# A change to a kernel

A Trainium2 kernel in raw Bass. Each change is traced through the code before it is run; then its result is given, and at the end why.

## The inputs

From the reference program:

~~~python
kernel_name = 'mk_macaron_d2_jaxref_r8_1c71b8'
~~~

The reference program's inputs, by name, type and shape:

~~~text
L0_attn_x: float32 [4, 512, 128]
L0_attn_wq: float32 [128, 128]
L0_attn_bq: float32 [128]
L0_attn_wk: float32 [128, 128]
L0_attn_bk: float32 [128]
L0_attn_wv: float32 [128, 128]
L0_attn_bv: float32 [128]
L0_attn_wo: float32 [128, 128]
L0_attn_bo: float32 [128]
L0_attn_rot_cos: float32 [512, 4]
L0_attn_rot_sin: float32 [512, 4]
L0_ffn_k0: bool [256, 512]
L0_ffn_k1: bool [512, 512]
L0_ffn_k2: bool [512, 128]
L0_ffn_s0: float32 []
L0_ffn_s1: float32 []
L0_ffn_s2: float32 []
L1_attn_W_write: float32 [128, 128]
L1_attn_W_read: float32 [128, 128]
L1_attn_W_beta: float32 [8, 128]
L1_attn_decay: float32 [8]
L1_ffn_Wqkv: float32 [6, 128, 3072]
L1_ffn_q_scale: float32 [6, 64]
L1_ffn_k_scale: float32 [6, 64]
L1_ffn_Wo: float32 [6, 1024, 128]
L1_ffn_ln_g: float32 [6, 128]
L1_ffn_ln_b: float32 [6, 128]
L1_ffn_W1: float32 [6, 128, 682]
L1_ffn_b1: float32 [6, 682]
L1_ffn_W2: float32 [6, 341, 128]
L1_ffn_b2: float32 [6, 128]
~~~

## The kernel

This version passes the check below. Parts that the changes do not touch are left out, as marked.

~~~python
from contextlib import ExitStack
import numpy as np
import concourse.bass as bass
from concourse import mybir
P = 128
F32 = mybir.dt.float32
BF16 = mybir.dt.bfloat16
U8 = mybir.dt.uint8
I32 = mybir.dt.int32
ALU = mybir.AluOpType
ACT = mybir.ActivationFunctionType
AXX = mybir.AxisListType.X
BATCH, SEQ, DIM = 4, 512, 128
# ... lines 14 to 17 left out
DEPTH, HEADS, DH, WIN = 6, 16, 64, 32
INNER = HEADS * DH
PAIRS = HEADS // 2
HALF = DH // 2
WINS = P // WIN
KEYS = 2 * WIN
HALO = WIN
# ... lines 25 to 36 left out
NORMS = 2 * HEADS + TILES
# ... lines 38 to 51 left out
class Step:
    def __init__(self, run, i, k):
        self.k, self.run, self.i = k, run, i
        self.T, self.A, self.B, self.C, self.D = [self.tile(age) for age in range(5)]
        self.chain, self.chain_before = self.chain_at(k), self.chain_at(k - 1)
        self.y, self.cen, self.bc, self.gate, self.up, self.down = [self.rows(at) for at in range(7, 13)]
    def tile(self, age):
        return Tile(self.run, self.i, self.k - age) if 0 <= self.k - age < TOTAL else None
    def rows(self, at):
# ... lines 61 to 87 left out
        step(Step(run, 0, k))
    with eng.Fori(0, 2) as i:
        for k in range(HEAD_STEPS, HEAD_STEPS + PERIOD):
            step(Step(run, i, k))
    for k in range(HEAD_STEPS + 2 * PERIOD, ALL_STEPS):
        step(Step(run, 0, k))
def spread(ap, axis, shape):
    return ap.unsqueeze(axis).broadcast_to(shape)
class Semaphores:
    def __init__(self, nc, ctx, stage):
        self.nc, self.ctx, self.stage, self.held = nc, ctx, stage, {}
    def __call__(self, name):
        if name not in self.held:
            self.held[name] = self.ctx.enter_context(self.nc.semaphore(f"{self.stage}_{name}"))
# ... lines 102 to 108 stand in the diff
    final_chain = Step(run, 0, TOTAL + 4).chain
    ctx = ExitStack()
    with ctx:
        def sb(name, shape, dt=F32):
            return ctx.enter_context(nc.sbuf_tensor(f"{tag}_{name}", shape, dt))
        def ps(name, shape):
            return ctx.enter_context(nc.psum_tensor(f"{tag}_{name}", shape, F32))
        w_qk = sb("w_qk", [P, 2, 2 * INNER])
        w_vT = sb("w_vT", [P, PAIRS, DIM])
        w_o = sb("w_o", [P, PAIRS, DIM])
        w_vo = sb("w_vo", [P, 2, 2, PAIRS, DIM])
        w_1 = sb("w_1", [P, 2, 2 * FFB, P])
        w_2 = sb("w_2", [P, 2, FFB, DIM])
        vec = sb("vec", [P, 2, VEC])
        b_h = sb("b_h", [P, 2, 2 * FFB])
        qk_scale = sb("qk_scale", [P, 2, DEPTH, DH])
        rot = sb("rot", [P, 2, 2, TILES, DH])
        rot_l = sb("rot_l", [P, 2, 2, 2, TILES, DH])
# ... lines 127 to 135 left out
        qT = sb("qT", [P, PAIRS, P])
        kT = sb("kT", [P, PAIRS, HALO + SEQ])
        x_tok = sb("x_tok", [P, TILES, 2, DIM])
        probs = sb("probs", [P, HEADS, KEYS])
        neg_max = sb("neg_max", [P, HEADS])
        row_sum = sb("row_sum", [P, HEADS])
        row_inv = sb("row_inv", [P, HEADS])
        pT = sb("pT", [P, 2, HEADS, WIN])
        px = sb("px", [P, 2, WINS, HEADS, WIN])
# ... lines 145 to 167 left out
        ps_t, ps_s = ps_w[:, 0:2, :], ps_w[:, 2:4, :]
        ps_y = ps("ps_y", [P, 512])
        ps_f = ps("ps_f", [P, 512])
        ps_heads = ps_s[:, :, :].rearrange("p a (h k) -> p (a h) k", k=KEYS)
# ... lines 172 to 227 left out
        def _(pe):
            def project(T, which, done):
                for c in range(2):
                    cols = slice(which * INNER + c * 512, which * INNER + (c + 1) * 512)
                    last = nc.tensor.matmul(ps_qk[:, c, :], Z[:, T.col:T.col + P], w_qk[:, T.parity, cols],
                                            start=True, stop=True)
                last.then_inc(done, 1)
            def turn(B, which, done):
                for p in range(PAIRS):
                    last = nc.tensor.transpose(ps_t[:, p // 4, (p % 4) * P:(p % 4 + 1) * P],
                                               qk[:, B.odd, which, p * P:(p + 1) * P], ident[:])
                last.then_inc(done, 1)
            def tokens(B):
                for half in range(2):
                    at = B.col - WIN * (1 - half)
# ... lines 243 to 252 stand in the diff
                        for h in range(2):
                            rows = slice(DH * h, DH * h + DH)
                            last = nc.tensor.matmul(
                                ps_heads[w * WIN:(w + 1) * WIN, h * PAIRS + p, :],
                                qT[rows, p, w * WIN:(w + 1) * WIN], kT[rows, p, col:col + KEYS],
                                start=False, stop=True, skip_group_check=True)
                last.then_inc(pe_s, 1)
            def gather(C):
                for half in range(2):
                    for w in range(WINS):
                        rows = slice(w * WIN, (w + 1) * WIN)
                        last = nc.tensor.matmul(ps_w[:, w, :], x_tok[rows, C.t, half, :],
                                                pT[rows, half].rearrange("p h q -> p (h q)"),
                                                start=half == 0, stop=half == 1)
                last.then_inc(pe_px, 1)
            def output(D, pairs):
                for p in pairs:
                    for h in range(2):
                        last = nc.tensor.matmul(
                            ps_y[:, D.t * P:(D.t + 1) * P].rearrange("p (w q) -> p w q", q=WIN),
                            w_vo[:, D.parity, h, p, :], px[:, D.odd, :, 2 * p + h, :],
                            start=p == 0 and h == 0, stop=p == PAIRS - 1 and h == 1, skip_group_check=True)
                return last
            def merge(layer, parity, quarter):
# ... lines 277 to 280 left out
                rows = slice(DH * (quarter % 2), DH * (quarter % 2) + DH)
                for j in range(4):
                    p = quarter // 2 * 4 + j
                    last = nc.tensor.matmul(ps_f[:, j * P:(j + 1) * P], w_vT[rows, p, :], w_o[rows, p, :],
                                            start=True, stop=True, skip_group_check=True)
# ... lines 286 to 309 left out
            def place_1(s):
# ... lines 311 to 315 left out
                if s.bias():
                    layer, parity = s.bias()
                    pe.wait_ge(w2_in[parity], (layer - parity) * 24 + 48)
                    for i in range(2 * FFB):
                        last = nc.tensor.matmul(ps_f[:, i:i + 1], w_1[:, parity, i, :], vec[:, parity, 1:2],
                                                start=True, stop=True, skip_group_check=True)
                    last.then_inc(pe_bias, 1)
                if s.cen:
# ... lines 324 to 328 left out
                    nc.tensor.matmul(ps_f[:], centre[:], Z[:, s.cen.col:s.cen.col + SEQ], start=True,
# ... lines 330 to 336 left out
            def place_2(s):
# ... lines 338 to 342 left out
                if s.cen:
                    pe.wait_ge(act_cen, s.cen.m + 1)
                    for t in range(TILES):
                        last = nc.tensor.matmul(ps_f[:, t:t + 1], xn_sq[:, t * P:(t + 1) * P], mean_col[:],
                                                start=True, stop=True, skip_group_check=True)
# ... lines 348 to 365 left out
            def broadcast(s):
# ... lines 367 to 371 left out
                for t in range(TILES):
                    last = nc.tensor.transpose(ps_f[:, t * P:(t + 1) * P], rstd[:, t:t + 1].broadcast_to([P, P]), ident[:])
# ... lines 374 to 382 left out
            def step(s):
# ... lines 384 to 426 left out
                if D:
                    output(D, range(last_pairs, PAIRS)).then_inc(pe_y, 1)
# ... lines 429 to 434 left out
            def finish(f, prev):
                pe.wait_ge(dve_y, f.m + 1)
                nc.tensor.matmul(ps_w[:, 0, :], centre[:], Z[:, f.col:f.col + SEQ], start=True, stop=True).then_inc(pe_cen, 1)
                pe.wait_ge(act_cen, f.m + 1)
                for t in range(TILES):
                    last = nc.tensor.matmul(ps_w[:, 1, t:t + 1], xn_sq[:, t * P:(t + 1) * P], mean_col[:],
                                            start=True, stop=True, skip_group_check=True)
# ... lines 442 to 447 left out
                for t in range(TILES):
                    last = nc.tensor.transpose(ps_w[:, 2, t * P:(t + 1) * P], rstd[:, t:t + 1].broadcast_to([P, P]), ident[:])
# ... lines 450 to 465 left out
        def _(act):
# ... lines 467 to 471 left out
            def gathered(C, half):
                pair = slice(2 - 2 * half, 4 - 2 * half)
# ... lines 474 to 567 left out
        def _(dve):
            lower, upper = slice(0, 64), slice(64, P)
# ... lines 570 to 579 left out
            def rotate_cos(T, which):
# ... lines 581 to 583 left out
                cos = spread(rot_l[:, T.parity, which, 0, T.t, :], 1, [P, HEADS, DH])
                nc.vector.tensor_tensor(turned[:, which, 0, :].rearrange("p (h d) -> p h d", d=DH),
                                        flat(ps_qk[:]).rearrange("p (h d) -> p h d", d=DH), cos, ALU.mult)
            def rotate_sin(T, which):
                swapped = flat(ps_qk[:]).rearrange("p (h two d) -> p h two d", two=2, d=HALF)[:, :, ::-1, :]
                sin = spread(rot_l[:, T.parity, which, 1, T.t, :].rearrange("p (two d) -> p two d", two=2),
                             1, [P, HEADS, 2, HALF])
                nc.vector.tensor_tensor(turned[:, which, 1, :].rearrange("p (h two d) -> p h two d", two=2, d=HALF),
                                        swapped, sin, ALU.mult).then_inc(dve_turn, 1)
            def sum_squares(T, which):
                nc.vector.reduce_sum(sumsq[:, which * HEADS:(which + 1) * HEADS, 0], squares[:, which, :]
                                     .rearrange("p (h d) -> p h d", d=DH), AXX).then_inc(dve_ss, 1)
            def residual(f, D):
                dve.wait_ge(pe_y, D.n + 1)
                for half, at in ((lower, f.col), (upper, f.col + 1)):
                    rows = Z[half, at:at + SEQ]
                    last = nc.vector.tensor_tensor(rows, ps_y[half, :], rows, ALU.add)
                last.then_inc(dve_y, 1)
            def feed(f):
                dve.wait_ge(pe_down, f.m + 1)
                for half, at in ((lower, f.col), (upper, f.col + 1)):
                    rows = Z[half, at:at + SEQ]
                    last = nc.vector.scalar_tensor_tensor(rows, ps_f[half, :], vec[half, f.parity, VEC - 1:VEC], rows,
# ... lines 607 to 625 left out
            def step(s):
# ... lines 627 to 631 left out
                if C:
                    dve.wait_ge(act_exp, C.n + 1)
                    nc.vector.reduce_sum(row_sum[:], probs[:], AXX).then_inc(dve_sum, 1)
# ... lines 635 to 664 left out
                if s.cen:
                    f = s.cen
                    dve.wait_ge(pe_var, f.m + 1)
                    nc.vector.tensor_scalar(sumsq[:, 2 * HEADS:NORMS, 0], ps_f[:, 0:TILES], EPS, 0.5,
# ... lines 669 to 671 left out
                if s.chain is not None:
# ... lines 673 to 678 left out
                    nc.vector.tensor_reduce(floor[:], sumsq[:], AXX, ALU.max).then_inc(dve_floor, 1)
                if B:
                    dve.wait_ge(pe_s, B.n + 1)
                    nc.vector.tensor_reduce(neg_max[:], ps_heads, AXX, ALU.max, negate=True).then_inc(dve_max, 1)
                if B:
# ... lines 684 to 687 left out
                    nc.vector.tensor_tensor(probs[:].rearrange("p (c h) k -> p h c k", h=2), by_half(ps_heads),
                                            by_half(spread(neg_max[:], 2, [P, HEADS, KEYS])),
# ... lines 690 to 698 left out
            def finish(f, prev):
                dve.wait_ge(pe_var, f.m + 1)
                nc.vector.tensor_scalar(sumsq[:, 2 * HEADS:NORMS, 0], ps_w[:, 1, 0:TILES], EPS, 0.5,
# ... lines 702 to 704 left out
                nc.vector.tensor_reduce(floor[:], sumsq[:], AXX, ALU.max).then_inc(dve_floor, 1)
# ... lines 706 to 722 left out
        def _(pool):
            def fold_scale(layer, parity):
                for which in range(2):
                    scale = qk_scale[:, which, bass.ds(layer, 1), :].rearrange("p a d -> p (a d)")
                    nc.gpsimd.tensor_tensor(rot_l[:, parity, which, 0, :, :], rot[:, which, 0, :, :],
                                            spread(scale, 1, [P, TILES, DH]), ALU.mult)
                    for d in range(2):
                        here = slice(d * HALF, (d + 1) * HALF)
                        there = slice((1 - d) * HALF, (2 - d) * HALF)
                        last = nc.gpsimd.tensor_tensor(rot_l[:, parity, which, 1, :, here], rot[:, which, 1, :, here],
                                                       spread(scale[:, there], 1, [P, TILES, HALF]), ALU.mult)
# ... lines 734 to 740 left out
            def invert_roots(chain, bc):
                pool.wait_ge(act_guess, chain + 1)
                y = bits[:].bitcast(F32)
                for k in range(NEWTONS):
# ... lines 745 to 753 left out
                    if bc and k == NEWTONS - 1:
                        rows = slice(2 * HEADS, NORMS)
                        nc.gpsimd.tensor_tensor(rstd[:], newton[:, rows], y[:, rows], ALU.mult).then_inc(pool_rstd, 1)
# ... lines 757 to 761 left out
            def normalise(A, which):
                pool.wait_ge(pool_add, A.n * 2 + which + 1)
                heads = qk[:, A.odd, which, :].rearrange("p (h d) -> p h d", d=DH)
                inv = inv_norm[:, which * HEADS:(which + 1) * HEADS]
                nc.gpsimd.tensor_tensor(heads, heads, spread(inv, 2, [P, HEADS, DH]), ALU.mult).then_inc(pool_qk, 1)
            def step(s):
# ... lines 768 to 770 left out
                if C:
                    pool.wait_ge(dve_inv, C.n + 1)
                    nc.gpsimd.tensor_tensor(probs[:], probs[:], spread(row_inv[:], 2, [P, HEADS, KEYS]),
# ... lines 774 to 790 left out
def rotary_tables():
    half = np.arange(0, DH, 2, dtype=np.float32)
    inv_freq = (1.0 / np.power(np.float32(10000.0), half / DH)).astype(np.float32)
    t = np.arange(SEQ, dtype=np.float32)
    freqs = (t[:, None] * inv_freq[None, :]).astype(np.float32).astype(np.float64)
    base = ((half + 0.4 * DH) / (1.4 * DH)).astype(np.float64)
    scale = base[None, :] ** ((t[:, None] - SEQ // 2) / (WIN // 2)).astype(np.float64)
    both = lambda a, b: np.concatenate([a, b], -1)
    cos, sin = np.cos(freqs), np.sin(freqs)
    rows = []
    for s in (16.0 * scale, 1.0 / scale):
        rows.append([both(cos * s, cos * s), both(-sin * s, sin * s)])
    rows = np.array(rows).astype(np.float32)
    rows = rows.reshape(2, 2, TILES, P, DH).transpose(3, 0, 1, 2, 4)
    return np.ascontiguousarray(rows.reshape(P, -1))
def window_mask():
    row = np.arange(P)
# ... lines 808 to 837 left out
def layer_norm(nc, run, sem, src, dst, consts, shifted=False, fetch=()):
    tag, base = f"n{run}", run * BATCH
    ident, centre, mean_col, eps = consts["ident"], consts["centre"], consts["mean_col"], consts["eps"]
    with ExitStack() as ctx:
        def sb(name, shape):
            return ctx.enter_context(nc.sbuf_tensor(f"{tag}_{name}", shape, F32))
# ... lines 844 to 856 left out
        def _(pe):
            def centred(b):
                nc.tensor.matmul(ps[:, b, :], centre[:], src[:, cols[b]], start=True, stop=True).then_inc(pe_cen, 1)
# ... lines 860 to 880 left out
        def _(act):
# ... lines 882 to 884 left out
            def root(b):
                act.wait_ge(pe_var, base + b + 1)
                nc.scalar.activation(std[:, b, :], ps_v[:, b, 0:TILES], ACT.Sqrt, bias=eps[:, 0:1]).then_inc(act_std, 1)
# ... lines 888 to 924 left out
def sign_ffn(nc, run, sem, XT, xn, signs, prepare=None):
    tag = f"f{run}"
    w0, w1, w2, s_use = [signs[n] for n in ("w0", "w1", "w2", "s_use")]
    with ExitStack() as ctx:
        def sb(name, shape, dt=F32):
            return ctx.enter_context(nc.sbuf_tensor(f"{tag}_{name}", shape, dt))
        h0, h1 = sb("h0", [P, 2, BLK, SEQ]), sb("h1", [P, 2, BLK, SEQ])
        ps = ctx.enter_context(nc.psum_tensor(f"{tag}_ps", [P, 8, SEQ], F32))
        diff, ready, ready_1 = sem("diff"), sem("ready"), sem("ready_1")
# ... lines 934 to 936 left out
        def _(pe):
# ... lines 938 to 944 left out
            pe.wait_ge(ready, 3)
# ... lines 946 to 967 left out
        def _(act):
# ... lines 969 to 973 left out
            act.wait_ge(ready, 3)
# ... lines 975 to 984 left out
        def _(dve):
            if run == 0:
# ... lines 987 to 989 left out
                nc.vector.tensor_scalar(s_use[:, 0:2], s_in[:, 0:2], 2.0, None, ALU.mult).then_inc(ready, 1)
                nc.vector.tensor_scalar(s_use[:, 2:3], s_in[:, 2:3], 0.5, None, ALU.mult).then_inc(ready, 1)
                dve.wait_ge(diff, 1)
                nc.vector.tensor_scalar(w0[:], w0[:], 2.0, None, ALU.mult).then_inc(ready, 1)
# ... lines 994 to 997 left out
            dve.wait_ge(ready, 3)
# ... lines 999 to 1006 left out
    return dict(k0=sb("f_k0", [P, 2, FF0], U8), k1=sb("f_k1", [P, BLK, FF0], U8), k2=sb("f_k2", [P, BLK, DIM], U8),
                s=sb("f_s", [P, 3]), w0=sb("f_w0", [P, FF0]), w1=sb("f_w1", [P, BLK, FF0]), w2=sb("f_w2", [P, BLK, DIM]),
                s_use=sb("f_s_use", [P, 3]))
# ... lines 1010 to 1026 left out
    return dict(w_in=sb("m_w_in", [P, 2, DIM]), cs=sb("m_cs", [P, 2, D0 // 2]), b_in=sb("m_b_in", [P, 2, 2 * GROUPS]),
                turn=sb("m_turn", [P, 4]), w_v=sb("m_w_v", [P, DIM]), b_v=sb("m_b_v", [P, 1]), w_o=sb("m_w_o", [P, DIM]),
                b_o=sb("m_b_o", [P, 1]), w_r=sb("m_w_r", [P, 2, GROUPS, 32]), b_r=sb("m_b_r", [P, 2, GROUPS]),
                prod=sb("m_prod", [P, 4, 2 * GROUPS, D0 // 2]), shifted=sb("m_shifted", [P, 2 * GROUPS]))
def mixed_prepare(nc, sem, mixed):
    w_in, cs, w_r, b_r, prod, turn = [mixed[n] for n in ("w_in", "cs", "w_r", "b_r", "prod", "turn")]
    products, rotated, biased, ready = [sem(n) for n in ("products", "rotated", "biased", "prepared")]
    def on_vector(dve):
# ... lines 1035 to 1052 left out
        nc.vector.tensor_scalar(w_r[:, 0, :, :], w_r[:, 0, :, :], root, None, ALU.mult).then_inc(ready, 1)
        dve.wait_ge(biased, 1)
        nc.vector.tensor_scalar(b_r[:, 0, :], b_r[:, 0, :], root, None, ALU.mult).then_inc(ready, 1)
        nc.vector.tensor_scalar(b_r[:, 1, :], b_r[:, 1, :], turn[:, 3:4], None, ALU.add).then_inc(ready, 1)
        dve.wait_ge(ready, 3)
    return on_vector
def mixed_attention(nc, tag, XT, xn, consts, mixed):
    ident = consts["ident"]
    w_v, b_v, w_o, b_o, w_r, b_r = [mixed[n] for n in ("w_v", "b_v", "w_o", "b_o", "w_r", "b_r")]
    with ExitStack() as ctx:
        def sb(name, shape, dt=F32):
            return ctx.enter_context(nc.sbuf_tensor(f"{tag}_{name}", shape, dt))
# ... lines 1065 to 1090 left out
        def _(pe):
# ... lines 1092 to 1106 left out
            def scores(s, n, which):
# ... lines 1108 to 1110 left out
                rows = pair_rows(i)[which]
# ... lines 1112 to 1117 left out
            for s in range(MIX_STEPS):
# ... lines 1119 to 1139 left out
                if 0 <= m < UNITS * KB:
# ... lines 1141 to 1146 left out
                    for r in range(QUADS):
                        k = 2 * m + (1 if r < 2 else 0)
                        last = nc.tensor.matmul(ps[32 * r:32 * r + D0 + 1, O_BANK, queries],
                                                V[:, u // J0, QUADS * (u % J0) + r, a, :], pT[:, k % 6, r % 2, queries],
                                                start=a == 0 and half == 0, stop=a == KB - 1,
                                                skip_group_check=True)
# ... lines 1153 to 1198 left out
        def _(dve):
# ... lines 1200 to 1210 left out
            for s in range(MIX_STEPS):
                if s < PAIR_STEPS:
                    u, i = divmod(s, QPAIRS)
                    for r in (2 * (i % 2), 2 * (i % 2) + 1):
                        dve.wait_ge(pe_ring, n + 1)
                        nc.vector.tensor_reduce(neg_max[:, u % 2, i // 2, 32 * r + D0:32 * r + D0 + 1], ps[:, n % RING, :],
                                                AXX, ALU.max, negate=True).then_inc(dve_ring, 1)
# ... lines 1218 to 1255 left out
def mixed_weights(i):
    A = lambda n: np.asarray(i[f"L0_attn_{n}"])
    rows = lambda v: np.broadcast_to(v.reshape(1, -1), (P, v.size))
# ... lines 1259 to 1261 left out
    both = lambda at: np.concatenate([part(A("bq"), at), part(A("bk"), at)], 1)
    of = lambda t: np.where(head[:, 0] > 0, t[d // 2 % (D0 // 2)], np.float32(0))
# ... lines 1264 to 1278 left out
CH, HD = 64, 8
# ... lines 1280 to 1296 left out
    at = USES.index(name)
# ... lines 1298 to 1302 left out
def place(product, quarter):
# ... lines 1304 to 1335 left out
def delta_memory(nc, tag, XT, xn, consts, weights):
    ident = consts["ident"]
    d_w, d_tab, fetched = weights
    with ExitStack() as ctx:
        def sb(name, shape, dt=F32):
            return ctx.enter_context(nc.sbuf_tensor(f"{tag}_{name}", shape, dt))
        def sem(name):
            return ctx.enter_context(nc.semaphore(f"{tag}_{name}"))
        tab, at = {}, 0
# ... lines 1345 to 1354 left out
        at = HD * CH + 2 * CH
# ... lines 1356 to 1361 left out
        sums, rinv = sb("sums", [P, NT * HD]), sb("rinv", [P, NT * HD])
# ... lines 1363 to 1375 left out
        X = sb("X", [P, TILES, HD, SUB])
        XTs = sb("XTs", [P, 2, SEQ])
        U = sb("U", [P, TILES, HD * DD + DD])
        S = sb("S", [P, 2, 2, HQ, SUB])
# ... lines 1380 to 1397 left out
        def _(pe):
# ... lines 1399 to 1412 left out
            def turn_reads(b):
# ... lines 1414 to 1421 left out
                for q in range(2):
                    for t in range(TILES):
                        last = nc.tensor.transpose(ps[:, 4 + q, t * P:(t + 1) * P],
                                                   rk_pad[:, b * TILES + t, q * HQ:(q + 1) * HQ, :].rearrange("p h d -> p (h d)"),
                                                   ident[:])
                last.then_inc(pe_rk, 1)
            def turn_writes(b):
                pe.wait_ge(act_rk, b + 1)
                pe.wait_ge(cleared, 4)
                for t in range(TILES):
                    for q in range(2):
                        last = nc.tensor.transpose(ps[:, 6 + t // 2, (t % 2) * 256 + q * P:(t % 2) * 256 + (q + 1) * P],
                                                   rkT[:, q, b, t * P:(t + 1) * P], ident[:])
                last.then_inc(pe_wk, 1)
            def values(b):
                for t in range(TILES):
                    n = b * TILES + t
                    last = nc.tensor.matmul(ps[:, 4, t * P:(t + 1) * P], xn[:, n * P:(n + 1) * P], w_v,
                                            start=True, stop=True, skip_group_check=True)
# ... lines 1441 to 1445 left out
            def gram_turned(b, t, q):
                for hr in range(HQ):
                    for c in range(2):
                        at = t * P + c * CH
                        last = nc.tensor.matmul(ps[CH * c:CH * c + CH, 4 + hr, (q * TILES + t) * CH:(q * TILES + t + 1) * CH],
                                                keys(b, q, hr, at, CH), keys_beta(b, q, hr, at, CH),
                                                start=True, stop=True, skip_group_check=True)
                return last
            def gram_blocks(b, t, q):
                for hr in range(HQ):
                    for a in range(4):
                        at, col = t * P + a * SUB, (q * TILES + t) * SUB
                        last = nc.tensor.matmul(ps[group(a), 4 + hr, col:col + SUB],
                                                keys_beta(b, q, hr, at, SUB), keys(b, q, hr, at, SUB),
                                                start=True, stop=True, skip_group_check=True)
                return last
            def gram_reads(b, t, q):
                for hr in range(HQ):
                    for c in range(2):
                        at = t * P + c * CH
                        last = nc.tensor.matmul(ps[CH * c:CH * c + CH, 4 + hr, (q * TILES + t) * CH:(q * TILES + t + 1) * CH],
                                                keys(b, q, hr, at, CH), rkT[group(hr), q, b, 1 + at:1 + at + CH],
                                                start=True, stop=True, skip_group_check=True)
                return last
            def first_half(b, t, q):
                for hr in range(HQ):
                    h = q * HQ + hr
                    for c in range(2):
                        g = group(2 * c)
                        last = nc.tensor.matmul(bank(b, "X1", t // 2)[g, (t % 2 * HD + h) * SUB:(t % 2 * HD + h + 1) * SUB],
                                                TT[g, b % 2, hr, q, t, :], R[g, b * TILES + t, h, :],
                                                start=True, stop=True, skip_group_check=True)
                return last
            def coupling(b, t, q):
                for hr in range(HQ):
                    h = q * HQ + hr
                    for c in range(2):
                        src, dst = group(2 * c), group(2 * c + 1)
                        last = nc.tensor.matmul(bank(b, "Y2", t // 2)[dst, (t % 2 * HD + h) * SUB:(t % 2 * HD + h + 1) * SUB],
                                                N_T[src, b % 2, hr, q, t, SUB:2 * SUB], X[src, t, h, :],
                                                start=True, stop=True, skip_group_check=True)
                return last
            def second_half(b, t, q):
                for hr in range(HQ):
                    h = q * HQ + hr
                    for c in range(2):
                        g = group(2 * c + 1)
                        last = nc.tensor.matmul(bank(b, "X2", t // 2)[g, (t % 2 * HD + h) * SUB:(t % 2 * HD + h + 1) * SUB],
                                                TT[g, b % 2, hr, q, t, :], Y[g, t, h, :],
                                                start=True, stop=True, skip_group_check=True)
# ... lines 1496 to 1541 left out
            def turn_solution(b):
# ... lines 1543 to 1545 left out
                for q in range(2):
                    for t in range(TILES):
                        last = nc.tensor.transpose(bank(b + 1, "XT", q)[:, t * P:(t + 1) * P],
                                                   X[:, t, q * HQ:(q + 1) * HQ, :].rearrange("p h d -> p (h d)"), ident[:])
                last.then_inc(pe_ring, 1)
            def state_step(b, n):
                t, rows = n // 2, slice(CH * (n % 2), CH * (n % 2) + CH)
# ... lines 1553 to 1560 left out
                for q in range(2):
                    nc.tensor.matmul(ps[rows, 4, q * 64:(q + 1) * 64], XTs[:, q, n * CH:(n + 1) * CH], S[:, n % 2, q, :, 0:DD],
                                     start=True, stop=True, skip_group_check=True)
                for q in range(2):
                    for hr in range(HQ):
                        g = group(hr)
                        last = nc.tensor.matmul(ps[g, 6, q * CH:(q + 1) * CH], S[g, n % 2, q, hr, :],
                                                wkbT[g, q, b, n * CH:(n + 1) * CH], start=True, stop=True,
                                                skip_group_check=True)
                last.then_inc(pe_s1, 1)
            def value_step(b, n):
                t, rows = n // 2, slice(CH * (n % 2), CH * (n % 2) + CH)
                pe.wait_ge(act_u, CHUNKS * b + n + 1)
                if n < CHUNKS - 1:
                    for q in range(2):
                        for hr in range(HQ):
                            nc.tensor.matmul(ps[group(hr), 5, q * 64:(q + 1) * 64], wk_dw[rows, b * TILES + t, q * HQ + hr, :],
                                             U[rows, t, q * 64:(q + 1) * 64], start=True, stop=True, skip_group_check=True)
                for q in range(2):
                    for hr in range(HQ):
                        h = q * HQ + hr
                        last = nc.tensor.matmul(ps[group(hr), 7, q * CH:(q + 1) * CH], U[rows, t, h * DD:h * DD + SUB],
                                                attnT[rows, b % 2, hr, q, t, :], start=True, stop=True, skip_group_check=True)
# ... lines 1584 to 1589 left out
            def between(b, product, quarter):
                at = place(product, quarter)
# ... lines 1592 to 1611 left out
            def couple_blocks(b, l, quarter):
                g, q = divmod(quarter, 2)
                for t in range(TILES):
                    col = (quarter * TILES + t) * SUB
                    for r in range(2):
                        for c in range(2):
                            rows, out = slice(CH * c, CH * c + CH), CH * (c ^ r)
                            last = nc.tensor.matmul(bank(b, f"W{l}", r)[out:out + CH, col:col + SUB],
                                                    M_T[rows, l % 2, 2 * g + r, q, t, :], T[rows, 2 * g + r, q, t, :],
                                                    start=True, stop=True, skip_group_check=True)
                return last
            def next_inverses(b, l, quarter):
                g, q = divmod(quarter, 2)
                for t in range(TILES):
                    col = (quarter * TILES + t) * SUB
                    for r in range(2):
                        for a in range(4):
                            y = group(traded(r, a))
                            last = nc.tensor.matmul(bank(b, f"T{l}", r)[group(a), col:col + SUB],
                                                    TT[y, b % 2, 2 * g + r, q, t, :], V[y, r, g, q, t, :],
                                                    start=True, stop=True, skip_group_check=True)
# ... lines 1633 to 1669 left out
        def _(act):
# ... lines 1671 to 1690 left out
            def take_values(b, n):
                rows = slice(CH * (n % 2), CH * (n % 2) + CH)
                act.wait_ge(pe_s1, CHUNKS * b + n + 1)
                act.wait_ge(cleared, 4)
                nc.scalar.activation(U[rows, n // 2, 0:HD * DD], ps[rows, 4, 0:HD * DD], ACT.Copy).then_inc(act_u, 1)
# ... lines 1696 to 1699 left out
            def between(b, product, quarter):
                at = place(product, quarter)
# ... lines 1702 to 1739 left out
        def _(dve):
            for b in range(BATCH):
                dve.wait_ge(act_sq, b + 1)
                nc.vector.reduce_sum(sums[:, b * 32:(b + 1) * 32],
                                     sq[:, b * SEQ:(b + 1) * SEQ].rearrange("p (g d) -> p g d", d=DD), AXX).then_inc(dve_sum, 1)
# ... lines 1745 to 1750 left out
            for b in range(BATCH):
                nc.vector.tensor_tensor(rk_pad[:, b * TILES:(b + 1) * TILES].rearrange("p t h d -> p (t h) d")[:, :, 0:DD],
                                        ps[:, b, :].rearrange("p (g d) -> p g d", d=DD),
                                        spread(rinv[:, b * 32:(b + 1) * 32], 2, [P, 32, DD]), ALU.mult).then_inc(dve_rk, 1)
            dve.wait_ge(act_rate, 2)
            hr_rate, h_rate, p_rate = rates[:, 0:HD], rates[:, HD:2 * HD], rates[:, 2 * HD:]
            nc.vector.tensor_tensor(decays, spread(tab["dist"], 1, [P, HD, CH]), spread(hr_rate, 2, [P, HD, CH]),
                                    ALU.mult).then_inc(dve_arg, 1)
            nc.vector.tensor_tensor(decT, spread(tab["pos_row"], 1, [P, 2, CH]), spread(p_rate, 2, [P, 2, CH]),
                                    ALU.mult).then_inc(dve_arg, 1)
            nc.vector.tensor_tensor(dec, spread(tab["pos"], 2, [P, 2, HD]), spread(h_rate, 1, [P, 2, HD]),
# ... lines 1762 to 1766 left out
            nc.vector.scalar_tensor_tensor(nbdec[:], beta[:], -1.0, spread(dec[:, 0, :], 1, [P, NT, HD]),
                                           ALU.mult, ALU.mult).then_inc(dve_tab, 1)
            nc.vector.tensor_tensor(LT[:], decays, spread(tab["neg_strict"], 1, [P, HD, CH]), ALU.mult).then_inc(dve_tab, 1)
            ones = spread(e_one, 2, [P, HD, SUB])
            nc.vector.tensor_tensor(LA0[:].rearrange("p h q j -> p (h q) j"), spread(tab["lev0"], 1, [P, HD, SUB]), ones,
                                    ALU.mult).then_inc(dve_tab, 1)
            nc.vector.tensor_tensor(LW[:], decays, spread(tab["incl"], 1, [P, HD, CH]), ALU.mult).then_inc(dve_tab, 1)
# ... lines 1774 to 1776 left out
            def take_writes(b):
                tiles = slice(b * TILES, (b + 1) * TILES)
                dve.wait_ge(pe_wk, b + 1)
                wk = ps[:, 6:8, :].rearrange("p a (t h d) -> p (a t) h d", h=HD, d=SUB)
                nc.vector.tensor_tensor(wk_dw[:, tiles].rearrange("p t h d -> p t (h d)"),
                                        ps[:, 6:8, :].rearrange("p a (t x) -> p (a t) x", t=2),
                                        spread(decW[:], 1, [P, TILES, HD * SUB]), ALU.mult).then_inc(dve_wk, 1)
                nc.vector.tensor_tensor(R[:, tiles].rearrange("p t h d -> p (t h) d")[:, :, 0:DD],
                                        ps[:, 6:8, :].rearrange("p a (g d) -> p (a g) d", d=SUB)[:, :, 0:DD],
                                        spread(nbdec[:, tiles].rearrange("p t h -> p (t h)"), 2, [P, TILES * HD, DD]),
                                        ALU.mult).then_inc(dve_wk, 1)
            def take_v(b):
                tiles = slice(b * TILES, (b + 1) * TILES)
                dve.wait_ge(pe_v, b + 1)
                nc.vector.tensor_tensor(R[:, tiles].rearrange("p t h d -> p (t h) d")[:, :, DD:2 * DD],
                                        ps[:, 4, :].rearrange("p (g d) -> p g d", d=DD),
                                        spread(beta[:, tiles].rearrange("p t h -> p (t h)"), 2, [P, TILES * HD, DD]),
                                        ALU.mult).then_inc(dve_r, 1)
            def take_gram_turned(b):
                dve.wait_ge(pe_g, 3 * b + 1)
                nc.vector.tensor_tensor(N_T[:, b % 2].rearrange("p h q t j -> p (h q) t j"),
                                        ps[:, 4:8, :].rearrange("p h (q t j) -> p (h q) t j", q=2, t=TILES),
                                        spread(LT[:], 2, [P, HD, TILES, CH]), ALU.mult).then_inc(dve_n, 1)
            def take_gram_blocks(b):
                dve.wait_ge(pe_g, 3 * b + 2)
                for q in range(2):
                    nc.vector.tensor_tensor(T[:, :, q], ps[:, 4:8, q * P:(q + 1) * P].rearrange("p h (t j) -> p h t j", t=TILES),
                                            spread(LA0[:, :, q, :], 2, [P, HQ, TILES, SUB]), ALU.mult).then_inc(dve_t0, 1)
            def take_gram_reads(b):
                dve.wait_ge(pe_g, 3 * b + 3)
                nc.vector.tensor_tensor(attnT[:, b % 2].rearrange("p h q t j -> p (h q) t j"),
                                        ps[:, 4:8, :].rearrange("p h (q t j) -> p (h q) t j", q=2, t=TILES),
                                        spread(LW[:], 2, [P, HD, TILES, CH]), ALU.mult).then_inc(dve_at, 1)
            def first_state(b):
                nc.vector.tensor_copy(S[:, 0, :, :, 0:DD],
                                      spread(tab["one_block"].rearrange("p (h d) -> p h d", d=DD), 1, [P, 2, HQ, DD])).then_inc(dve_s, 1)
            def next_state(b, n):
                dve.wait_ge(pe_s2, CHUNKS * b + n + 1)
                if n < CHUNKS - 1:
                    nc.vector.tensor_tensor(kv[:], ps[:, 5, 0:2 * 64].rearrange("p (q x) -> p q x", q=2),
                                            spread(tab["blocks"], 1, [P, 2, HQ * DD]), ALU.mult).then_inc(dve_kv, 1)
# ... lines 1818 to 1827 left out
            def add_output(b):
                dve.wait_ge(pe_y, b + 1)
                dve.wait_ge(pool_xn, b + 1)
                cols = slice(b * SEQ, (b + 1) * SEQ)
                nc.vector.tensor_tensor(XT[:, cols], XT[:, cols], ps[:, 4, :], ALU.add).then_inc(dve_y, 1)
            def between(b, product, quarter):
                at = place(product, quarter)
# ... lines 1835 to 1849 left out
            def turn_inverses(b):
# ... lines 1851 to 1853 left out
                low, high = slice(0, CH), slice(CH, P)
                nc.vector.transpose(out[high, 1], T_r[low, 1])
                nc.vector.transpose(out[low, 1], T_r[high, 1]).then_inc(dve_tt, 1)
            def levels(b):
# ... lines 1858 to 1863 left out
                for l in range(NL):
                    for k in range(4):
                        if k == 3:
                            dve.wait_ge(pe_ring, ring_use(b, f"W{l}") + 1)
                            nc.vector.tensor_tensor(V[:].rearrange("p r g q t j -> p (r g q t) j"),
                                                    pair(b, f"W{l}").rearrange("p (m j) -> p m j", j=SUB),
                                                    spread(tab["ident32"], 1, [P, 2 * 2 * 2 * TILES, SUB]),
# ... lines 1871 to 1883 left out
            nc.vector.tensor_copy(decW[:].rearrange("p (h d) -> p h d", d=SUB), spread(dec[:, 1, :], 2, [P, HD, SUB])
# ... lines 1885 to 1918 left out
        def _(pool):
# ... lines 1920 to 1928 left out
            def mask_level(b, l):
# ... lines 1930 to 1935 left out
                nc.gpsimd.tensor_tensor(M_T[:, l % 2].rearrange("p h q t j -> p (h q t) j"),
                                        N_T[:, b % 2].rearrange("p h q t j -> p (h q t) j"),
                                        spread(tab["levT"][:, l * CH:(l + 1) * CH], 1, [P, HQ * 2 * TILES, CH]),
                                        ALU.mult).then_inc(pool_m, 1)
            def unit_diagonal(b):
                pool.wait_ge(dve_t0, 2 * b + 2)
                M = T[:].rearrange("p h q t j -> p (h q t) j")
                nc.gpsimd.tensor_tensor(M, M, spread(tab["ident32"], 1, [P, HQ * 2 * TILES, SUB]), ALU.add).then_inc(pool_t, 1)
            def decay_reads(b):
                pool.wait_ge(pe_g, 3 * b + 2)
                pool.wait_ge(act_rate, 3)
                for q in range(2):
                    last = nc.gpsimd.tensor_tensor(wkbT[:, q, b, :].rearrange("p (c i) -> p c i", i=CH),
                                                   rkT[:, q, b, 1:SEQ + 1].rearrange("p (c i) -> p c i", i=CH),
                                                   spread(decT[:, q, :], 1, [P, CHUNKS, CH]), ALU.mult)
                last.then_inc(pool_rd, 1)
            scale_writes(0)
            for b in range(BATCH):
# ... lines 1954 to 1958 left out
                mask_level(b, 2)
                if b == 0:
                    scale_writes(2)
                mask_level(b, 3)
                if b == 0:
                    scale_writes(3)
                    for k in range(BATCH):
                        cols = slice(k * SEQ, (k + 1) * SEQ)
                        nc.gpsimd.tensor_tensor(XT[:, cols], XT[:, cols], xn[:, cols], ALU.add).then_inc(pool_xn, 1)
                decay_reads(b)
def build(nc, dram, out):
    with ExitStack() as ctx:
        def sb(name, shape, dt=F32):
            return ctx.enter_context(nc.sbuf_tensor(name, shape, dt))
        XT, ZT = sb("XT", [P, TOKENS]), sb("ZT", [P, TOKENS + 2 * P])
# ... lines 1974 to 1979 stand in the diff
        norm_sems, sign_sems, window_sems, mixed_sems = [
            Semaphores(nc, ctx, s) for s in ("norm", "sign", "window", "mixed")]
        front = ExitStack()
        front_sb = lambda name, shape, dt=F32: front.enter_context(nc.sbuf_tensor(name, shape, dt))
        signs, mixed = sign_tensors(front_sb), mixed_tensors(front_sb)
        signs["loaded"], mixed["loaded"] = sign_sems("loaded"), mixed_sems("loaded")
        with nc.Block() as block:
            @block.sync
            def _(sp):
                sp.dma_start(XT[:], dram["x"]).then_inc(loaded, 16)
                sp.dma_start(ident[:], dram["ident"]).then_inc(loaded, 16)
                sp.dma_start(mask_in[:].rearrange("p a k -> p (a k)"), dram["mask"]).then_inc(loaded, 16)
                for name in ("k0", "k1", "k2"):
                    sp.dma_start(signs[name][:].rearrange("p a b -> p (a b)"), dram[name]).then_inc(signs["loaded"], 16)
                sp.dma_start(signs["s"][:], dram["s"]).then_inc(signs["loaded"], 16)
                for name in ("w_in", "cs", "b_in"):
                    sp.dma_start(mixed[name][:].rearrange("p a b -> p (a b)"), dram[name]).then_inc(mixed["loaded"], 16)
                for name, given in (("turn", "turn"), ("w_v", "w_v"), ("b_v", "b_v"), ("w_o", "a_w_o"), ("b_o", "b_o")):
                    sp.dma_start(mixed[name][:], dram[given]).then_inc(mixed["loaded"], 16)
            @block.vector
            def _(dve):
                nc.vector.memset(eps[:], EPS).then_inc(ready, 1)
                nc.vector.memset(one[:], 1.0).then_inc(ready, 1)
                nc.vector.memset(ZT[:, TOKENS:], 0.0).then_inc(ready, 1)
                dve.wait_ge(loaded, 3 * 16)
                nc.vector.tensor_copy(ident_b[:], ident[:]).then_inc(ready, 1)
# ... lines 2006 to 2013 stand in the diff
        layer_norm(nc, 1, norm_sems, XT, ZT, consts)
        mixed_attention(nc, "a0", XT, ZT, consts, mixed)
        layer_norm(nc, 2, norm_sems, XT, ZT, consts)
        sign_ffn(nc, 1, sign_sems, XT, ZT, signs)
        front.close()
        layer_norm(nc, 3, norm_sems, XT, ZT, consts, shifted=True)
        windowed_layers(nc, 0, window_sems, ZT, consts, dram, XT, added)
        d_w, d_tab = [sb(n, [P, dram[n].shape[1]]) for n in ("d_w", "d_tab")]
        layer_norm(nc, 4, norm_sems, XT, ZT, consts, fetch=((d_w, dram["d_w"], fetched), (d_tab, dram["d_tab"], fetched)))
        delta_memory(nc, "a1", XT, ZT, consts, (d_w, d_tab, fetched))
        layer_norm(nc, 5, norm_sems, XT, ZT, consts, shifted=True)
        windowed_layers(nc, 1, window_sems, ZT, consts, dram, XT, added, (out, stored))
def kernel(**inputs):
    import concourse.bacc as bacc
    from concourse.bass_utils import run_bass_kernel_spmd as run
    arrays = {"x": np.ascontiguousarray(np.asarray(inputs["L0_attn_x"]).reshape(TOKENS, DIM).T),
              "ident": np.eye(P, dtype=np.float32), "mask": window_mask(), "rot": rotary_tables()}
# ... lines 2031 to 2036 left out
    dram["kept_w_vo"] = nc.dram_tensor("kept_w_vo", (DEPTH, P, 2 * PAIRS * DIM), F32, kind="Internal").ap()
# ... lines 2038 to 2040 left out
~~~

## The check

Each version is built for the chip and then run in the instruction-level simulator with its race detector on. The run must end, and the outputs must be finite and agree with the reference within bounds. A version can fail by a data race, a semaphore race, a deadlock, NaN or inf, wrong values, a read of memory that it has not written, or a refusal by the build. The simulator fills memory that was never written with NaN and refuses most reads of bytes that still belong to an earlier tile.

## Change 1, to the kernel above

~~~diff
--- before.py
+++ after.py
@@ -102,7 +102,7 @@
         return self.held[name]
 def windowed_layers(nc, run, sem, Z, consts, dram, XT, added, store=None):
     tag = f"w{run}"
-    ident, ident_b, mask = consts["ident"], consts["ident_b"], consts["mask"]
+    ident, ident_b, each_b, mask = consts["ident"], consts["ident_b"], consts["each_b"], consts["mask"]
     centre, mean_col = consts["centre"], consts["mean_col"]
     N0, M0, L0 = run * TOTAL, run * DEPTH * BATCH, run * DEPTH
     final, before_final = Rows(run, 0, DEPTH * BATCH - 1), Rows(run, 0, DEPTH * BATCH - 2)
@@ -243,10 +243,16 @@
                     last = nc.tensor.transpose(ps_f[:, half * P:(half + 1) * P], Z[:, at:at + P], ident[:])
                 last.then_inc(pe_xt, 1)
             def scores(B):
-                for a in range(2):
-                    nc.tensor.matmul(ps_s[:, a, :], ident_b[:],
-                                     spread(mask[:, min(B.t, 1), :], 1, [P, HEADS // 2, KEYS]),
-                                     start=True, stop=False, skip_group_check=True)
+                if B.t:
+                    for r in range(WINS):
+                        rows, some = slice(WIN * r, WIN * r + WIN), HEADS // WINS
+                        nc.tensor.matmul(ps_heads[:, (r % 2) * PAIRS + (r // 2) * some:(r % 2) * PAIRS + (r // 2 + 1) * some, :],
+                                         each_b[rows, :], spread(mask[rows, 1, :], 1, [WIN, some, KEYS]),
+                                         start=True, stop=False, skip_group_check=True)
+                else:
+                    for a in range(2):
+                        nc.tensor.matmul(ps_s[:, a, :], ident_b[:], spread(mask[:, 0, :], 1, [P, HEADS // 2, KEYS]),
+                                         start=True, stop=False, skip_group_check=True)
                 for p in range(PAIRS):
                     for w in range(WINS):
                         col = B.t * P + w * WIN
@@ -1974,6 +1980,7 @@
         ident, ident_b = sb("ident", [P, P]), sb("ident_b", [P, P], BF16)
         centre, mean_col = sb("centre", [P, P]), sb("mean_col", [P, 1])
         mask_in, mask = sb("mask_in", [P, 2, KEYS]), sb("mask", [P, 2, KEYS], BF16)
+        place, each_b = sb("place", [P, WIN]), sb("each_b", [P, P], BF16)
         eps, one = sb("eps", [P, 1]), sb("one", [P, 1])
         loaded, ready, stored, added, fetched = [
             ctx.enter_context(nc.semaphore(n)) for n in ("loaded", "ready", "stored", "added", "fetched")]
@@ -2006,8 +2013,12 @@
                 nc.vector.tensor_copy(mask[:], mask_in[:]).then_inc(ready, 1)
                 nc.vector.tensor_scalar(centre[:], ident[:], 1.0 / DIM, None, ALU.subtract).then_inc(ready, 1)
                 nc.vector.memset(mean_col[:], 1.0 / DIM).then_inc(ready, 1)
-                dve.wait_ge(ready, 7)
-        consts = dict(ident=ident, ident_b=ident_b, mask=mask, eps=eps, one=one, centre=centre,
+                nc.vector.reduce_sum(place[:], ident[:].rearrange("p (w i) -> p i w", i=WIN), AXX).then_inc(ready, 1)
+                dve.wait_ge(ready, 8)
+                nc.vector.tensor_copy(each_b[:].rearrange("p (w i) -> p w i", i=WIN), spread(place[:], 1, [P, WINS, WIN])
+                                      ).then_inc(ready, 1)
+                dve.wait_ge(ready, 9)
+        consts = dict(ident=ident, ident_b=ident_b, each_b=each_b, mask=mask, eps=eps, one=one, centre=centre,
                       mean_col=mean_col)
         layer_norm(nc, 0, norm_sems, XT, ZT, consts)
         sign_ffn(nc, 0, sign_sems, XT, ZT, signs, mixed_prepare(nc, mixed_sems, mixed))
~~~

### Trace

1. Hunks in order.
- `windowed_layers` header: unpacks a new name, `each_b`, from `consts`.
- `scores(B)`: for B.t != 0 the two K=128 mask matmuls become four K=32 matmuls. They write slices of `ps_heads`, the two banks of `ps_s`. For B.t == 0 the old pair remains, with index 0.
- `build` allocation: `place` [128,32] fp32 and `each_b` [128,128] bf16.
- `build` vector block: a `reduce_sum` into `place`, a wait at 8, a copy into `each_b`, a wait at 9, all on `ready`.
- `consts` gains `each_b`.

2. Is `each_b` written before it is read, and with the right content? `place[p,i]` sums `ident[p, 32w+i]` over w, which is 1 where p mod 32 == i. The copy spreads it over w, so `each_b[p, 32w+i]` is 1 where p mod 32 == i. The values 0 and 1 are exact in bf16. `dve.wait_ge(loaded, 3 * 16)` stands before the first printed read of `ident`, so `ident` has landed. The writer and the key in `consts` agree.

3. Do the `ready` counts hold? The increments are: eps 1, one 2, ZT 3, ident_b 4, mask 5, centre 6, mean_col 7, place 8. `dve.wait_ge(ready, 8)` therefore requires all eight, `reduce_sum` included, before `place` is read. This matters because the Trainium skill's Vector engine page says a same-engine read after write needs a semaphore. The copy brings the count to 9 and the block ends on `dve.wait_ge(ready, 9)`. All increments come from one engine and every wait takes the full sum, so no count is ambiguous. The local `place` hides the module function only inside `build`, whose printed lines never call it.

4. Space: 128 B for `place` and 256 B for `each_b`, 384 B per partition. The total cannot be formed from the printed lines, and the growth is small.

5. Operand shapes of the new matmuls. The stationary `each_b[rows, :]` is [32,128] and the moving operand is [32,4,64], so N = 256. The output `ps_heads[:, 4 heads, :]` is [128,4,64], 256 fp32 = 1 KiB, half a bank. Both inputs start at partition 32r (0, 32, 64 or 96), which are legal row-tile positions, and both are bf16. The operands are legal.

6. What value does each matmul put down? out[m,n] = sum over k of each_b[32r+k, m] * mask[32r+k, 1, n] = mask[32r + m mod 32, 1, n]. This equals the old mask only if mask 1 repeats every 32 rows. The body of `window_mask` is left out, so that point stays undecided.

7. Which banks do the four trips touch? `ps_heads` is `"p a (h k) -> p (a h) k"` with k = 64, so heads 0..7 are bank a=0 and heads 8..15 are bank a=1. With `some` = 4 and PAIRS = 8:
- r=0: heads 0..3, bank 0, columns 0..255.
- r=1: heads 8..11, bank 1, columns 0..255.
- r=2: 0 + 1*4, heads 4..7, bank 0, columns 256..511.
- r=3: heads 12..15, bank 1, columns 256..511.
All 16 heads are covered, each once. Each bank is now opened by two matmuls, and both carry `start=True`.

8. Does the second `start=True` harm the first? The Trainium skill's PSUM page states that a first-flag matmul clears the written bits, not the data, over the whole 2 KiB bank in every quadrant it writes. All four quadrants are written here. Bits by hand for bank 0:
- after r=0: columns 0..255 set, 256..511 clear.
- after r=2: the whole bank is cleared, then 256..511 set; columns 0..255 are clear, though the mask data still lies there.
Bank 1 ends the same way after r=1 and r=3.

9. What do the score matmuls then do? They write `ps_heads[w * WIN:(w + 1) * WIN, h * PAIRS + p, :]` with `start=False`. Trip p=0, w=0, h=0: head 0, partitions 0..31, columns 0..63, bits clear, so the product overwrites the mask. h=1: head 8, bank 1, the same. The middle trip p=3 writes heads 3 and 11, also clear. At p=4 heads 4 and 12 have set bits and add onto the mask. The last trip, p=7, w=3, writes heads 7 and 15 and adds. A write to head 0 sets only head 0's columns in its quadrant, so it does not restore the bits of heads 1..3. Heads 0..3 and 8..11 thus lose the mask entirely for every B with t = 1, 2, 3.

10. Could the old form have had the same effect? There each bank was opened once, by one 512-column matmul, so every bit was set before the scores. The branch for t=0 keeps this. The printed `start=a == 0 and half == 0` in `mixed_attention` also opens its shared bank only once.

11. Does the loss reach the output? `neg_max` and the subtraction feeding `probs` both read `ps_heads`, and no printed line applies the mask again. Queries of half the heads then attend to keys the mask excluded, among 64 keys. The row maximum is taken over the unmasked scores as well, so the exponentials stay bounded and the sums positive. The result is finite but wrong, over six layers and both windowed runs.

12. Can the row tiles also collide? r=0 (rows 0..31) and r=2 (rows 64..95) write bank 0 in the same quadrants from different row tiles. Likewise r=2 is followed by the h=0 score matmul, rows 0..63, into bank 0. The PSUM page says that software must keep different row tiles out of one bank at the same time. One matmul stands between them in issue order, and no semaphore separates them. A bank conflict is therefore possible, depending on overlap and on whether it is detected.

13. Ordering against other engines: the new matmuls occupy the place of the old ones, before the same `last.then_inc(pe_s, 1)`. No wait was removed, and `last` still comes from the score loop.

14. Weighing. The cleared bits are certain on every schedule: half the heads lose their mask in three tiles of every four. The row-tile conflict is only possible and ranks second. Setup counts, shapes and space close. The forecast is a run that ends with finite outputs that disagree with the reference.

Verdict before the run: it gives wrong values (chance of passing: 4 in 100).

### Result

The version failed with a data race.

~~~text
PsumBankConflict: PSUM bank conflict (core 0): PE WRITE(w0_ps_w) and the earlier PE WRITE(w0_ps_w) both use PSUM bank 4, partitions 0-31, and nothing orders them: the earlier instruction is PE instruction #1789 and engine PE is only synchronized with PE instructions through #1788. PSUM collision: two Tensor Engine matmuls from different row tiles (stationary operands at SBUF partitions 0 and 64, tiling mode 32x128) write the same PSUM bank quadrant (partitions 0-127 and 0-127) without ordering. The PE array runs different row tiles of one tiling mode concurrently; on trn2 this is NRT error 1004 (PSUM_COLLISION) at 4 or more fp32 columns per matmul and silently wrong sums at 1-2 columns.
Prior Instruction I-4349 :  PE Matmult wait:S[window_act_px]>=1 out=[dt.float32@w0_ps_w_set+1024:[[2048, 128], [1, 256]]] in=[dt.bfloat16@mask_set+64:[[128, 32], [0, 4], [1, 64]], dt.bfloat16@each_b_set:[[128, 32], [1, 128]]] start_tensor_calc=True stop_tensor_calc=False tile_size=(32, 128) tile_position=(0, 0) 
Current Instruction I-4351 :  PE Matmult out=[dt.float32@w0_ps_w_set+1280:[[2048, 128], [1, 256]]] in=[dt.bfloat16@mask_set+8256:[[128, 32], [0, 4], [1, 64]], dt.bfloat16@each_b_set+8192:[[128, 32], [1, 128]]] start_tensor_calc=True stop_tensor_calc=False tile_size=(32, 128) tile_position=(64, 0) 
~~~

## Trying a fix

Step 12 found it: I-4349 (PE #1789) is trip `r=0` at tile (0, 0), I-4351 trip `r=2` at (64, 0). Offsets 1024 and 1280 are both `ps_s[:, 0, :]`, bank 4. A repair needs one row tile per bank, which also mends step 8.

~~~diff
--- before.py
+++ after.py
@@ -245,8 +245,7 @@
             def scores(B):
                 if B.t:
-                    for r in range(WINS):
-                        rows, some = slice(WIN * r, WIN * r + WIN), HEADS // WINS
-                        nc.tensor.matmul(ps_heads[:, (r % 2) * PAIRS + (r // 2) * some:(r % 2) * PAIRS + (r // 2 + 1) * some, :],
-                                         each_b[rows, :], spread(mask[rows, 1, :], 1, [WIN, some, KEYS]),
+                    for a in range(2):
+                        rows = slice(DH * a, DH * a + WIN)
+                        nc.tensor.matmul(ps_s[:, a, :], each_b[rows, :], spread(mask[rows, 1, :], 1, [WIN, HEADS // 2, KEYS]),
                                          start=True, stop=False, skip_group_check=True)
                 else:
~~~

Rows 0..31 fill bank `a=0` and rows 64..95 bank `a=1`, 512 columns each, so no two mask tiles share a bank and one start sets every column's bit. The score matmuls use rows 0..63 and 64..127 on the same banks, covering those array rows. No count or allocation moves. The remaining risks are the change of tiling mode before the scores and a mask 1 that does not repeat every 32 rows; both look unlikely. Chance of passing: 88 in 100.

The patched version passed the check.

The run confirms that the pair is gone and that the outputs agree, in the simulator only, as the patched version was not run on a chip. This cures the fault: each bank takes one mask row tile, with no added wait. It gives up half the split, two tiles for four. The fix's sentence that a repair "needs one row tile per bank" is too strong: an explicit order between the two tiles would also have removed the reported conflict, though not the cleared bits of step 8. The forecast's "look unlikely" about mask 1 guessed at the left-out `window_mask`; the agreeing outputs bear it out.

## Why change 1 failed

The deciding rule, in the message and on the Trainium skill's PSUM page, is that issue order does not keep different row tiles of one tiling mode apart in a bank and quadrant. A chip would be harmed: the page measures error 1004 at four or more fp32 columns. Before the change, K=128 mask matmuls, one per bank, left no such pair.

The trace in hindsight. Step 12 named the reported pair; step 14 misranked it as "only possible and ranks second". Step 12 had made the conflict depend "on overlap and on whether it is detected". The check fails a version by a data race, and nothing in the printed loop orders r=0 before r=2, so the missing order holds on every schedule. It is met at the loop's third matmul, before any output is compared.

Step 10 is wrong on a side point, that the `start` in `mixed_attention` opens its shared bank only once. The condition does not name `r`, so every trip of `for r in range(QUADS)` opens the bank, each for the partitions that begin at `32 * r`.

Step 12 also counts r=2 and "the h=0 score matmul" as a pair of the same kind. That score matmul contracts 64 rows, not 32, and the message's rule speaks of row tiles "of one tiling mode", so this second pair was not established.

The lost written bits of steps 8 and 9 follow from the PSUM page, but no run reached their wrong values. The patched version lacks that fault: each bank gets one `start=True` over all 512 columns.

To carry over. When matmuls run in row tiles, list stationary start partition, bank and quadrants for each one: two different row tiles of one tiling mode in one bank and quadrant need an explicit order. Treat that missing order as certain, and as met before any comparison of values.
